# A change to a kernel

A Trainium2 kernel in raw Bass. Each change is traced through the code before it is run; then its result is given, and at the end why.

## The inputs

From the reference program:

~~~python
kernel_name = 'mk_conv_preact_d4_conv_nhwc64_r2_b68665'
~~~

The reference program's inputs, by name, type and shape:

~~~text
x: float32 [1, 256, 256, 32]
L0_conv_src_mask: int32 [1, 256]
L0_conv_norm_scale: float32 [32]
L0_conv_norm_bias: float32 [32]
L0_conv_Wl: float32 [32, 64]
L0_conv_bl: float32 [64]
L0_conv_Wr: float32 [32, 64]
L0_conv_br: float32 [64]
L0_conv_Wlg: float32 [32, 64]
L0_conv_blg: float32 [64]
L0_conv_Wrg: float32 [32, 64]
L0_conv_brg: float32 [64]
L0_conv_Wog: float32 [32, 64]
L0_conv_bog: float32 [64]
L0_conv_out_norm_scale: float32 [64]
L0_conv_out_norm_bias: float32 [64]
L0_conv_Wo: float32 [64, 32]
L0_conv_bo: float32 [32]
L1_conv_src_mask: int32 [1, 256]
L1_conv_norm_scale: float32 [32]
L1_conv_norm_bias: float32 [32]
L1_conv_Wl: float32 [32, 64]
L1_conv_bl: float32 [64]
L1_conv_Wr: float32 [32, 64]
L1_conv_br: float32 [64]
L1_conv_Wlg: float32 [32, 64]
L1_conv_blg: float32 [64]
L1_conv_Wrg: float32 [32, 64]
L1_conv_brg: float32 [64]
L1_conv_Wog: float32 [32, 64]
L1_conv_bog: float32 [64]
L1_conv_out_norm_scale: float32 [64]
L1_conv_out_norm_bias: float32 [64]
L1_conv_Wo: float32 [64, 32]
L1_conv_bo: float32 [32]
L2_conv_src_mask: int32 [1, 256]
L2_conv_norm_scale: float32 [32]
L2_conv_norm_bias: float32 [32]
L2_conv_Wl: float32 [32, 64]
L2_conv_bl: float32 [64]
L2_conv_Wr: float32 [32, 64]
L2_conv_br: float32 [64]
L2_conv_Wlg: float32 [32, 64]
L2_conv_blg: float32 [64]
L2_conv_Wrg: float32 [32, 64]
L2_conv_brg: float32 [64]
L2_conv_Wog: float32 [32, 64]
L2_conv_bog: float32 [64]
L2_conv_out_norm_scale: float32 [64]
L2_conv_out_norm_bias: float32 [64]
L2_conv_Wo: float32 [64, 32]
L2_conv_bo: float32 [32]
L3_conv_W_in: float32 [32, 128]
L3_conv_conv_w: float32 [64, 4]
L3_conv_conv_b: float32 [64]
L3_conv_W_x: float32 [64, 34]
L3_conv_W_dt: float32 [2, 64]
L3_conv_b_dt: float32 [64]
L3_conv_A_log: float32 [64, 16]
L3_conv_D_skip: float32 [64]
L3_conv_W_out: float32 [64, 32]
~~~

## The kernel

This version passes the check below. Parts that the changes do not touch are left out, as marked.

~~~python
from contextlib import ExitStack
import concourse.bass as bass
from concourse import mybir
P = 128
F32 = mybir.dt.float32
BF16 = mybir.dt.bfloat16
I32 = mybir.dt.int32
ALU = mybir.AluOpType
ACT = mybir.ActivationFunctionType
def mamba_layer(nc, shared, dt_dram, out):
    T, N = out.shape[2], out.shape[1]
    DM = 32
    D = 64
    TAPS = 4
    G = 4
    NG = N // G
    SUB = 2
    CHUNKS = NG // SUB
    HALF = SUB * T
    W = 2 * HALF
    DG = 8
    S = 2 * DG
    DA_RING = H_RING = 4
    DTB_RING = 4
    LAG = 3
    with ExitStack() as ctx:
        def sb(name, shape, dt=F32):
            return ctx.enter_context(nc.sbuf_tensor("m_" + name, shape, dt))
        def ps(name, shape, dt=F32):
            return ctx.enter_context(nc.psum_tensor("m_" + name, shape, dt))
        def sem(name):
# ... lines 32 to 38 stand in the diff
        gn_bias = sb("gn_bias", [P, 1])
        (avg, w_in, conv_w, w_z, wx_dt, w_dt, w_bc, w_out, w_skip, vecs, a_log, spread, gather) = (t for t, _ in shared.weights)
        w_conv = sb("w_conv", [P, TAPS // 2, P])
        w_dt2 = sb("w_dt2", [P, P])
# ... lines 43 to 52 stand in the diff
        cs = [sb(f"cs{q}", [P, W]) for q in range(2)]
        dtb = [sb(f"dtb{i}", [P, W]) for i in range(DTB_RING)]
        da = sb("da", [P, DA_RING, 2 * SUB, T])
        hs = sb("hs", [P, H_RING, W])
        gated = sb("gated", [P, W])
        fin = sb("fin", [P, HALF])
        pb = [ps(f"pb{i}", [P, W]) for i in range(2)]
        misc = [ps(f"misc{i}", [P, HALF]) for i in range(2)]
        py = [ps(f"py{q}", [P, HALF]) for q in range(2)]
        zeroed, stat_done, avg_done, gn_log, gn_ready = (
            sem(n) for n in ("zeroed", "stat_done", "avg_done", "gn_log", "gn_ready"))
# ... lines 64 to 66 left out
        with nc.Block() as block:
            @block.scalar
            def _(a):
                a.wait_ge(w_ready, ALL_W)
                nc.scalar.activation(a_neg[:, :], a_log[:, :], ACT.Exp).then_inc(a_exp, 1)
                a.wait_ge(avg_done, 2)
                a.wait_ge(zeroed, 1)
                nc.scalar.activation(gn_scale[:, :], misc[0][:, 1:2], ACT.Ln, bias=eps[:, 0:1]).then_inc(gn_log, 1)
                a.wait_ge(gn_log, 1)
                nc.scalar.activation(gn_scale[:, :], gn_scale[:, :], ACT.Exp, scale=-0.5).then_inc(gn_ready, 1)
                a.wait_ge(wdt_ready, 1)
                nc.scalar.copy(w_dt2[:, :], misc[1][:, 0:P]).then_inc(wdt_copied, 1)
            @block.tensor
            def _(pe):
                pe.wait_ge(w_ready, ALL_W)
                nc.tensor.matmul(misc[1][:, 0:P], wx_dt[:, :], w_dt[:, :], start=True, stop=True).then_inc(wdt_ready, 1)
                pe.wait_ge(stat_done, 1)
                nc.tensor.matmul(misc[0][:, 0:1], avg[:, :], mean_var[:, 0:1], start=True, stop=True).then_inc(avg_done, 1)
                pe.wait_ge(stat_done, 2)
# ... lines 86 to 92 stand in the diff
                nc.vector.memset(da[:, :, :, 0:1], 0.0)
                v.wait_ge(w_ready, ALL_W)
                for t in range(TAPS // 2):
                    nc.vector.tensor_tensor(w_conv[:, t, :], w_in[:, :], conv_w[:, t, :], ALU.mult)
                v.wait_ge(a_exp, 1)
                nc.vector.tensor_scalar(a_neg[:, :], a_neg[:, :], -1.0, None, ALU.mult).then_inc(a_ready, 1)
                nc.vector.bn_aggr(mean_var[:, :], shared.stats[:, :, :]).then_inc(stat_done, 1)
                v.wait_ge(avg_done, 1)
                v.wait_ge(stat_done, 1)
                nc.vector.tensor_tensor(group_dev[:, 0:1], misc[0][:, 0:1], mean_var[:, 0:1], ALU.subtract).then_inc(a_ready, 1)
                v.wait_ge(a_ready, 2)
                nc.vector.scalar_tensor_tensor(group_dev[:, 1:2], group_dev[:, 0:1], group_dev[:, 0:1],
                                               mean_var[:, 1:2], ALU.mult, ALU.add).then_inc(stat_done, 1)
# ... lines 106 to 115 stand in the diff
        misc_used = [sem(f"misc_used{i}") for i in range(2)]
        dt_stored = [sem(f"dt_stored{i}") for i in range(2)]
# ... lines 118 to 158 stand in the diff
                    if kind == NEXT2:
                        pre(k + 2, par, op)
                    elif kind == PRE:
                        pre(k + 1, 1 - par, op)
                    elif kind == OWN:
                        pre(k, par, op)
                    else:
                        post(k - 1, 1 - par, op)
            def chunk(k, par, kinds, first=False, last=False):
                for s in range(S):
                    steps(k, par, s, first, last)
                    share(k, par, kinds, s)
            for k, kinds in ((-2, (NEXT2,)), (-1, (PRE,)), (-1, (NEXT2,))):
# ... lines 172 to 181 stand in the diff
                steps(CHUNKS, 0, "drain", False, False)
            for s in range(S):
                share(CHUNKS, 0, (POST,), s)
        def half(q):
            return slice(q * HALF, (q + 1) * HALF)
        with nc.Block() as block:
            @block.tensor
            def _(pe):
                def pre(k, par, op):
                    if op == "x":
                        for q in range(2):
                            pe.wait_ge(xg_ready, 2 * k + q + 1)
                            if early(k, 1):
                                pe.wait_ge(xg_first, q + 1)
                            if not early(k, 1):
                                pe.wait_ge(misc_used[q], use(k, "x"))
                            for t in range(TAPS // 2):
                                m = nc.tensor.matmul(misc[q][:, :], w_conv[:, t, :], xg[par][:, q, :, t:t + T],
                                                     start=(t == 0), stop=(t == TAPS // 2 - 1))
                            m.then_inc(misc_ready[q], 1)
                    elif op == "z":
                        for q in range(2):
                            pe.wait_ge(misc_used[q], use(k, "z"))
                            nc.tensor.matmul(misc[q][:, :], w_z[:, :], xg[par][0:P // 2, q, :, TAPS - 1:TAPS - 1 + T],
                                             start=True, stop=True).then_inc(misc_ready[q], 1)
                    elif op == "dt":
                        for q in range(2):
                            pe.wait_ge(misc_used[q], use(k, "dt"))
                            nc.tensor.matmul(misc[q][:, :], w_dt2[:, :], act[par][:, half(q)],
                                             start=True, stop=True).then_inc(misc_ready[q], 1)
                    else:
                        b, q = "bc".index(op[0]), int(op[2])
                        for n in range(2):
                            pe.wait_ge(misc_used[n], use(k, op))
                        for n in range(2):
                            rows = slice(D * n, D * n + D)
                            nc.tensor.matmul(misc[n][:, :], w_bc[rows, b, :], act[par][rows, half(q)],
                                             start=True, stop=True).then_inc(misc_ready[n], 1)
                def sum_states(k, par, s):
                    g = S * k + s
                    q, dg = divmod(s, DG)
                    if dg == 0:
                        if not early(k, 1):
# ... lines 225 to 228 left out
                        nc.tensor.matmul(py[q][:, :], w_skip[:, :], act[par][:, half(q)], start=True, stop=False,
                                         skip_group_check=True)
                    pe.wait_ge(hc_ready, g + 1)
                    for n in range(2):
                        m = nc.tensor.matmul(py[q][D * n:D * n + D, :], gather[:, dg, :], hs[:, s % H_RING, half(n)],
                                             start=False, stop=(dg == DG - 1), skip_group_check=True)
                    m.then_inc(hc_used, 1)
                def steps(k, par, s, first, last):
                    if s == "drain":
                        for late in range(S - LAG, S):
                            sum_states(k - 1, 1 - par, late)
                        return
                    g = S * k + s
                    q, dg = divmod(s, DG)
                    if dg == 0:
                        pe.wait_ge(dtx_ready, 2 * k + q + 1)
                    if not (first and s < 2):
                        pe.wait_ge(h_ready, g - 1)
                    for n in range(2):
                        rows = slice(D * n, D * n + D)
                        m = nc.tensor.matmul(pb[s % 2][:, half(n)], spread[rows, dg, :], dtx[par][rows, half(q)],
                                             start=True, stop=True)
                    m.then_inc(b_ready, 1)
                    if s >= LAG:
                        sum_states(k, par, s - LAG)
                    elif not first:
                        sum_states(k - 1, 1 - par, S - LAG + s)
                def post(k, par, op):
                    pe.wait_ge(y_gated, 2 * k + 2)
                    for q in range(2):
# ... lines 259 to 265 stand in the diff
                a.wait_ge(shared.x_in, shared.X_LOADS)
                a.wait_ge(shared.x_in_pool, shared.X_LOADS_POOL)
                def take(k, par, q):
                    a.wait_ge(hc_used, S * k + DG * (q + 1))
                    if q == 0 and not early(k, 1):
                        a.wait_ge(o_ready, k)
                    nc.scalar.copy(gated[:, half(q)], py[q][:, :]).then_inc(y_taken, 1)
                def pre(k, par, op):
                    if op == "take0":
                        take(k, par, 0)
                    elif op in ("xg0", "xg1"):
                        q = int(op[2])
                        rows = slice(2 * DM * q, 2 * DM * q + 2 * DM)
                        if not early(k, 2):
                            a.wait_ge(misc_ready[q], use(k - 2, "z") + 1)
                        for shift in (0,) if early(k, 1) else (0, 2):
                            first = TAPS - 1 - shift
                            m = nc.scalar.activation(
                                xg[par][P // 4 * shift:P // 4 * shift + P // 2, q, :, first:first + T],
# ... lines 285 to 293 stand in the diff
                        for q in range(2):
# ... lines 295 to 303 stand in the diff
                            a.wait_ge(misc_ready[q], use(k, "z") + 1)
# ... lines 305 to 348 stand in the diff
                        if not early(k, 1):
                            a.wait_ge(busy, S * k if q else S * k - DG)
                        for n in range(2):
                            a.wait_ge(misc_ready[n], use(k, op) + 1)
                            nc.scalar.copy(dst[q][:, half(n)], misc[n][:, :]).then_inc(misc_used[n], 1)
                def decay(k, par, s, first):
                    g = S * k + s
                    a.wait_ge(dtb_loaded[s % DTB_RING], 16 * (S // DTB_RING * k + s // DTB_RING + 1))
                    if not (first and s < DA_RING):
                        a.wait_ge(h_ready, g - DA_RING + 1)
                    dg = s % DG
                    nc.scalar.activation(da[:, s % DA_RING, :, 1:T],
                                         dtb[s % DTB_RING][:, :].rearrange("p (r t) -> p r t", t=T)[:, :, 1:T],
                                         ACT.Exp, scale=a_neg[:, dg:dg + 1]).then_inc(da_ready, 1)
                def steps(k, par, s, first, last):
                    if first and s == 0:
                        decay(k, par, 0, True)
                    if s + 1 < S:
                        decay(k, par, s + 1, first)
                    elif not last:
                        decay(k + 1, 1 - par, 0, False)
                def post(k, par, op):
                    if op == "take1":
                        return take(k, par, 1)
                    a.wait_ge(fin_done, k + 1)
# ... lines 374 to 380 stand in the diff
                    if q == 0:
                        v.wait_ge(shared.x_in, shared.X_LOADS)
                        v.wait_ge(shared.x_in_pool, shared.X_LOADS_POOL)
                        v.wait_ge(gn_ready, 2)
# ... lines 385 to 421 stand in the diff
                    if dg == 0:
                        v.wait_ge(misc_used[0], use(k, f"bq{q}") + 1)
                        v.wait_ge(misc_used[1], use(k, f"bq{q}") + 1)
                    v.wait_ge(b_ready, g + 1)
                    nc.vector.tensor_tensor(pb[s % 2][:, :], pb[s % 2][:, :], bs[q][:, :], ALU.mult).then_inc(u_done, 1)
                    v.wait_ge(u_done, g + 1)
                    v.wait_ge(da_ready, g + 1)
                    if not (first and s < H_RING):
                        v.wait_ge(hc_used, g - H_RING + 1)
                    nc.vector.tensor_tensor_scan(hs[:, s % H_RING, :], da[:, s % DA_RING, :, :].rearrange("p r t -> p (r t)"),
                                                 pb[s % 2][:, :], 0.0, ALU.mult, ALU.add).then_inc(h_ready, 1)
                def post(k, par, op):
                    v.wait_ge(o_ready, k + 1)
                    if not early(k, 1):
                        v.wait_ge(stored, 16 * G * k)
                    nc.vector.tensor_tensor(fin[:, :].rearrange("p (n t) -> p n t", n=SUB),
# ... lines 438 to 444 stand in the diff
                    g = S * k + s
                    q, dg = divmod(s, DG)
                    if dg == 0:
                        g_.wait_ge(misc_used[0], use(k, f"cq{q}") + 1)
                        g_.wait_ge(misc_used[1], use(k, f"cq{q}") + 1)
                    g_.wait_ge(h_ready, g + 1)
                    nc.gpsimd.tensor_tensor(hs[:, s % H_RING, :], hs[:, s % H_RING, :], cs[q][:, :],
                                            ALU.mult).then_inc(hc_ready, 1)
                def gate(k, par, q):
                    g_.wait_ge(y_taken, 2 * k + q + 1)
                    g_.wait_ge(misc_used[q], use(k, "z") + 1)
                    nc.gpsimd.tensor_tensor(gated[:, half(q)], gated[:, half(q)], act[par][:, W + q * HALF:W + (q + 1) * HALF],
                                            ALU.mult).then_inc(y_gated, 1)
# ... lines 458 to 480 stand in the diff
                    g = S * k + s
                    q, dg = divmod(s, DG)
                    if s == 0:
                        sp.wait_ge(dt_stored[par], stores_of(k, par))
                    elif not (first and s < DTB_RING):
                        sp.wait_ge(da_ready, g - DTB_RING + 1)
                    rows = dt_dram[par, q, DG * dg:DG * dg + DG, :, :].rearrange("d n c -> d (n c)")
# ... lines 488 to 494 stand in the diff
HID = 64
BAND = 4
TAPS_B = 2 * BAND + 1
UNIT = 512
HALFROWS = 32
UNITS = 16
LAYERS = 3
TRI_W = ("w_r", "w_rg", "w_l", "w_lg", "w_og")
DIAG = HALFROWS * TAPS_B
LROW = 15 * TAPS_B
# ... lines 505 to 507 left out
def triangle_layers(nc, w, scratch, x3, shared):
    left_dram, corner_dram, r_dram, v_dram = scratch
    LEFT = 2 * TAPS_B * HID
    T_RING, G_RING, SQ_RING, W_RING = 6, 4, 4, 3
    with ExitStack() as ctx:
        def sb(name, shape, dt=F32):
            return ctx.enter_context(nc.sbuf_tensor("t_" + name, shape, dt))
# ... lines 515 to 522 left out
        gate = sb("gate", [P, G_RING, UNIT])
# ... lines 524 to 539 left out
        bias, mean_var, group_dev, eps = (small[:, a:b] for a, b in ((0, 5), (5, 7), (7, 9), (9, 11)))
# ... lines 541 to 559 left out
        def tile_rows(t, row):
            return bass.AP(t.tensor, t.offset + row * HID * COLS, [[COLS, P], [2 * HID * COLS, 2], [1, COLS]])
        def pair(t, p):
            return t[2 * C * p:2 * C * p + 2 * C]
        def gate_slot(i):
            if i < G_RING:
                return gate[:, i, :]
# ... lines 567 to 572 left out
        in_block1 = {n: (b, i) for b, blk in enumerate(BLOCKS1) for i, n in enumerate(blk)}
        in_block3 = {n: (b, i) for b, blk in enumerate(BLOCKS3) for i, n in enumerate(blk)}
        TILES = 68
        KINDS = ("c1", "weights", "lt", "bc1", "bc3", "a1", "left", "a3", "gate1", "val1", "v1", "v3", "y1", "y2", "root1", "root3", "band")
        def plan():
            steps = [{k: [] for k in KINDS} for _ in range(90)]
            for n in A3:
                for kind, lag in (("a1", 0), ("gate1", 12), ("val1", 13)):
                    steps[n + lag][kind].append(n)
                steps[max(n // 2 * 2 - 1, 0)]["c1"].append(n)
                steps[n // 2 * 2 + 10]["bc1"].append(n)
                steps[n // 4 * 4 + 4]["v1"].append(n)
                steps[A3_STEP[n]]["a3"].append(n)
                steps[A3_STEP[n // 2 * 2 + 1] + 1]["v3"].append(n)
                steps[A3_STEP[n] + 1]["y1"].append(n)
                steps[A3_STEP[n + 1] + 1 if n + 1 in A3 else A3_STEP[n] + 2]["y2"].append(n)
            for b, blk in enumerate(BLOCKS1):
                steps[blk[-1] + 2]["root1"].append(b)
            steps[3]["weights"].append(0)
            for part, s in enumerate((1, 2, 10, 11, 12)):
                steps[s]["left"].append(part)
            for k in range(3):
                steps[14 + k]["lt"].append(k)
# ... lines 596 to 731 left out
        use, at, release = numbering()
# ... lines 733 to 754 left out
        def tile_free(eng, key):
# ... lines 756 to 759 left out
            if kind == "r":
                eng.wait_ge(tile_stored[at[before]], use[l, "stored", n, p])
            else:
                eng.wait_ge(full[2], use[l, "y1", n])
        X_GROUP = lambda n: 0 if n < 16 else 1 if n < 24 else 2 if n < 28 else 3
        def hand_over(eng, lo, hi, groups=range(COLS // HID), arrived=shared.x_in):
# ... lines 766 to 768 left out
        with nc.Block() as block:
            @block.sync
            def _(sp):
                for part in range(4):
                    o = 16 * COLS * part
                    sp.dma_start(xc[:, BAND + o:BAND + o + 16 * COLS], w["x_cm"][:, o:o + 16 * COLS]).then_inc(x_loaded[part], 16)
                def store_right(l, n):
                    for p in range(2):
                        sp.wait_ge(free[2 + p], use[l, "val", n, p])
# ... lines 778 to 780 left out
                def out_stored(l, q):
                    for slot in range(W_RING):
                        sp.wait_ge(win_stored[slot], use[l, "outs", q][slot])
                def load_out(l, n):
# ... lines 785 to 790 left out
                    for p in range(2):
# ... lines 792 to 796 left out
                        sp.dma_start(tile[:, slot, :].rearrange("q (r k) -> q r k", r=2), src).then_inc(tile_loaded[slot], 16)
                def store_window(l, q):
                    slot = at[l, "chunk", q]
                    t = 2 * q + 1
                    for tt in (t - 1, t):
                        sp.wait_ge(free[band_bank(tt)], use[l, "band", tt])
# ... lines 803 to 812 left out
                def store_x(n):
                    sp.wait_ge(x_done, 2 * UNITS * (LAYERS - 1) + n + 1)
# ... lines 815 to 818 left out
                for l in range(LAYERS):
                    if l > 0:
                        sp.wait_ge(full[3], use[l - 1, "y2", 2 * UNITS - 1])
                        sp.wait_ge(free[3], use[l - 1, "y2", 2 * UNITS - 1])
                    for dst, name in layer_loads:
                        sp.dma_start(dst[tuple(slice(None) for _ in dst.shape)], w[f"l{l}_{name}"]).then_inc(w_loaded, 16)
                    for s, st in enumerate(STEPS):
# ... lines 826 to 832 left out
                        if l == LAYERS - 1:
                            if s == 61:
                                t = TILES - 1
                                sp.wait_ge(full[band_bank(t)], use[l, "band", t])
                                for dst, name in shared.weights:
                                    sp.dma_start(dst[tuple(slice(None) for _ in dst.shape)], w[name]).then_inc(shared.w_in, 16)
# ... lines 839 to 841 left out
                sp.wait_ge(x_stored[3], 16 * 4 * 4)
                hand_over(sp, first_row(28, 0), first_row(16, 1))
            @block.tensor
            def _(pe):
# ... lines 846 to 858 left out
                def bias_columns(l):
                    pe.wait_ge(w_loaded, ALL_W * (l + 1))
                    wait_bank(3, (l, "bias"))
# ... lines 862 to 919 left out
                def project(l, kind, n, mat, first, flip=0):
                    for p in range(2):
                        wait_bank(first + p, (l, kind, n, p))
                    for g in range(4):
# ... lines 924 to 928 left out
                        if g % 2 == 1:
                            m.then_inc(full[first + p], 1)
# ... lines 931 to 937 left out
                def spread_rstd(l, n):
                    rows, i = rstd_rows(l, "root1", n)
# ... lines 940 to 955 left out
                for l in range(LAYERS):
                    prepare(l)
                    for s, st in enumerate(STEPS):
# ... lines 959 to 1021 left out
                        for n in st["bc3"]:
                            rows, i = rstd_rows(l, "root3", n)
# ... lines 1024 to 1029 left out
            def _(a):
# ... lines 1031 to 1038 left out
                def norm_root(l):
# ... lines 1040 to 1043 left out
                    nc.scalar.activation(gn_scale[:, :], bank[1][:, 0:1], ACT.Ln, bias=eps[:, 0:1]).then_inc(free[1], 1)
                    a.wait_ge(free[1], use[l, "dev"])
                    nc.scalar.activation(gn_scale[:, :], gn_scale[:, :], ACT.Exp, scale=-0.5).then_inc(gn_rs, 1)
# ... lines 1047 to 1051 left out
                def root(l, kind, b, rows):
# ... lines 1053 to 1058 left out
                    nc.scalar.activation(rstd[0:rows, k % 2, :], bank[6][0:rows, :], ACT.Ln, bias=eps[0:rows, 1:2]).then_inc(log_done, 1)
                    a.wait_ge(log_done, k)
                    nc.scalar.activation(rstd[0:rows, k % 2, :], rstd[0:rows, k % 2, :], ACT.Exp, scale=-0.5).then_inc(rstd_done, 1)
                def left_side(l, part):
                    for w_ in range(2) if part == 0 else ():
                        a.wait_ge(full[2 + w_], use[l, "ldiag", w_])
                        nc.scalar.activation(xd[:, w_, :], bank[2 + w_][:, 0:DIAG], ACT.Identity, bias=norm_b[:, 0:1])
                        nc.scalar.activation(sd[:, w_, :], bank[2 + w_][:, 0:DIAG], ACT.Square, bias=norm_b[:, 0:1]).then_inc(free[2 + w_], 1)
                    for w_ in range(2) if part == 1 else ():
                        tables(LOGS)
                        a.wait_ge(full[4 + w_], use[l, "lvar", w_])
                        nc.scalar.activation(sd[:, w_, :], bank[4 + w_][:, 0:DIAG], ACT.Ln, bias=eps[:, 1:2]).then_inc(free[4 + w_], 1)
                        a.wait_ge(free[4 + w_], use[l, "lvar", w_])
                        nc.scalar.activation(sd[:, w_, :], sd[:, w_, :], ACT.Exp, scale=-0.5).then_inc(lroot_done, 1)
                    if part in (2, 3):
                        tables(SIGS)
                        a.wait_ge(bias_done, l + 1)
                        for p in range(2):
# ... lines 1077 to 1079 left out
                            nc.scalar.activation(sl[:, p, :], bank[4 + p][:, 0:DIAG], ACT.Sigmoid, bias=bias[:, 2:3]).then_inc(free[4 + p], 1)
# ... lines 1081 to 1092 left out
                def open_gates(l, n):
                    for p in range(2):
# ... lines 1095 to 1097 left out
                        nc.scalar.activation(gate_slot(at[key]), bank[4 + p][:, :], ACT.Sigmoid, bias=bias[:, 4:5]).then_inc(free[4 + p], 1)
                for l in range(LAYERS):
                    norm_root(l)
                    a.wait_ge(free[2], use[l, "shift"])
                    for st in STEPS:
# ... lines 1103 to 1106 left out
                        for n in st["a1"]:
# ... lines 1108 to 1110 left out
                            nc.scalar.activation(xn_unit(n), bank[n % 2][:, :], ACT.Identity, bias=norm_b[:, 0:1]).then_inc(free[n % 2], 1)
# ... lines 1112 to 1131 left out
                        for n in st["gate1"]:
                            tables(SIGS)
                            for p in range(2):
                                key = (l, "sig", n, p)
                                a.wait_ge(full[4 + p], use[l, "gate", n, p])
                                gate_free(key)
                                nc.scalar.activation(gate[:, at[key], :], bank[4 + p][:, :], ACT.Sigmoid, bias=bias[:, 3:4]).then_inc(free[4 + p], 1)
# ... lines 1139 to 1146 left out
            def _(v):
# ... lines 1148 to 1156 left out
                def prepare(l):
# ... lines 1158 to 1162 left out
                    nc.vector.tensor_tensor(group_dev[:, 0:1], bank[0][:, 0:1], mean_var[:, 0:1], ALU.subtract).then_inc(free[0], 1)
                    v.wait_ge(free[0], use[l, "mean"])
                    nc.vector.scalar_tensor_tensor(group_dev[:, 1:2], group_dev[:, 0:1], group_dev[:, 0:1],
                                                   mean_var[:, 1:2], ALU.mult, ALU.add).then_inc(stat_done, 1)
                    v.wait_ge(consts, 16 * len(const_loads))
                    v.wait_ge(gn_rs, l + 1)
                    nc.vector.tensor_scalar(norm_w[:, :], center32[:, :], gn_scale[:, 0:1], None, ALU.mult).then_inc(gn_out, 1)
                    v.wait_ge(full[2], use[l, "shift"])
                    nc.vector.tensor_scalar(norm_b[:, :], bank[2][:, 0:1], -1.0, None, ALU.mult).then_inc(free[2], 1)
                def scale_weights(l):
                    v.wait_ge(w_loaded, ALL_W * (l + 1))
                    v.wait_ge(full[3], use[l, "bias"])
                    nc.vector.tensor_tensor(bias[:, :], bank[3][:, 0:5], vec64[:, 0:5], ALU.add).then_inc(free[3], 1)
                    v.wait_ge(free[3], use[l, "bias"])
# ... lines 1177 to 1180 left out
                    nc.vector.tensor_scalar(w_ob[:, :], w_o[:, :], vec64[:, 6:7], None, ALU.mult).then_inc(mask_done, 1)
                    v.wait_ge(mask_done, l + 1)
                    nc.vector.tensor_scalar(w_o[:, :], w_o[:, :], vec64[:, 5:6], None, ALU.mult).then_inc(w_scaled, 1)
                def left_side(l, part):
                    for w_ in range(2) if part == 1 else ():
                        v.wait_ge(lroot_done, 2 * l + w_ + 1)
                        nc.vector.tensor_tensor(xd[:, w_, :], xd[:, w_, :], sd[:, w_, :], ALU.mult).then_inc(lnorm_done, 1)
# ... lines 1188 to 1203 left out
                    for again in range(2):
                        nc.vector.tensor_tensor(l4, l4, mask_rows[:, :, BAND:BAND + 1].to_broadcast(
                            [P, P, TAPS_B]), ALU.mult).then_inc(l_masked, 1)
                        v.wait_ge(l_masked, 3 * l + 1 + again)
                    nc.vector.tensor_tensor(l4, l4, mask_rows, ALU.mult).then_inc(l_masked, 1)
                def normalize(l, n):
                    b = bc1_bank(n)
                    v.wait_ge(full[b], use[l, "bc1", n])
                    nc.vector.tensor_tensor(xn_unit(n), xn_unit(n), bank[b][:, :], ALU.mult).then_inc(free[b], 1)
                def band(l, t):
# ... lines 1214 to 1218 left out
                    nc.vector.tensor_tensor(vwin[:, slot, UNIT * j:UNIT * j + UNIT].rearrange("p (h k) -> p h k", k=COLS),
                                            bank[b][:, :].rearrange("p (h k) -> p h k", k=COLS),
                                            mask_k[:, :].unsqueeze(1).to_broadcast([P, 2, COLS]), ALU.mult).then_inc(free[b], 1)
                for l in range(LAYERS):
                    prepare(l)
                    for s, st in enumerate(STEPS):
# ... lines 1225 to 1230 left out
                        for n in st["y2"]:
                            v.wait_ge(full[3], use[l, "y2", n])
                            nc.vector.scalar_tensor_tensor(x_unit(n), bank[3][:, :], vec32[:, 2:3], x_unit(n),
                                                           ALU.add, ALU.add).then_inc(free[3], 1)
# ... lines 1235 to 1237 left out
                        for n in st["a3"]:
                            for p in range(2):
# ... lines 1240 to 1242 left out
                                nc.vector.tensor_tensor(tile[:, slot, :], bank[p][:, :], gate_slot(at[l, "open", n, p]),
                                                        ALU.mult).then_inc(free[p], 1)
                        for n in st["val1"]:
                            for p in range(2):
                                key = (l, "r", n, p)
                                v.wait_ge(free[4 + p], use[l, "gate", n, p])
                                v.wait_ge(full[2 + p], use[l, "val", n, p])
                                tile_free(v, key)
                                nc.vector.scalar_tensor_tensor(tile[:, at[key], :], bank[2 + p][:, :], bias[:, 1:2],
                                                               gate[:, at[l, "sig", n, p], :], ALU.add, ALU.mult).then_inc(free[2 + p], 1)
# ... lines 1253 to 1256 left out
                        for n in st["bc3"]:
# ... lines 1258 to 1260 left out
                            nc.vector.tensor_tensor(xn_unit(n), xn_unit(n), bank[b][:, :], ALU.mult).then_inc(free[b], 1)
# ... lines 1262 to 1366 left out
def _layout(f):
# ... lines 1368 to 1390 left out
    for g in range(4):
        p, half = divmod(g, 2)
# ... lines 1393 to 1400 left out
    for layer in range(3):
# ... lines 1402 to 1412 left out
        rows = np.stack([np.concatenate([rows_of(p, half)[w_].reshape(8, 2, 2)[:, odd].reshape(-1)
                                         for w_ in range(2) for odd in range(2) for p in range(2)]) for half in range(2)])
        rows = padded[rows[:, :, None] + np.arange(TAPS_B)]
# ... lines 1416 to 1451 left out
        self.xm = self.big[:, :].rearrange("p (t n) -> p t n", t=ROWS)
# ... lines 1453 to 1483 left out
    dt_dram = nc.dram_tensor("dt_rows", (2, 2, 64, 2, 512), F32, kind="Internal").ap()
# ... lines 1485 to 1487 left out
~~~

## The check

Each version is built for the chip and then run in the instruction-level simulator with its race detector on. The run must end, and the outputs must be finite and agree with the reference within bounds. A version can fail by a data race, a semaphore race, a deadlock, NaN or inf, wrong values, a read of memory that it has not written, or a refusal by the build. The simulator fills memory that was never written with NaN and refuses most reads of bytes that still belong to an earlier tile.

## Change 1, to the kernel above

~~~diff
--- before.py
+++ after.py
@@ -32,7 +32,6 @@
             return ctx.enter_context(nc.semaphore("m_" + name))
         xm = shared.xm
         eps = sb("eps", [P, 1])
-        minus_one = sb("minus_one", [P, 1])
         mean_var = sb("mean_var", [P, 2])
         group_dev = sb("group_dev", [P, 2])
         gn_scale = sb("gn_scale", [P, 1])
@@ -43,10 +42,7 @@
         conv_b, b_dt = (vecs[:, i:i + 1] for i in range(2))
         a_neg = sb("a_neg", [P, DG])
         xg = [sb(f"xg{i}", [P, 2, SUB, TAPS - 1 + T]) for i in range(2)]
-        sp_u = sb("sp_u", [P, W])
         act = [sb(f"act{i}", [P, 2 * W]) for i in range(2)]
-        sp_x = sb("sp_x", [P, W])
-        sp_v = sb("sp_v", [P, W])
         dt = sb("dt", [P, W])
         dtx = [sb(f"dtx{i}", [P, W]) for i in range(2)]
         bs = [sb(f"bs{q}", [P, W]) for q in range(2)]
@@ -86,7 +82,6 @@
                 nc.tensor.matmul(misc[0][:, 1:2], avg[:, :], group_dev[:, 1:2], start=True, stop=True).then_inc(avg_done, 1)
             @block.vector
             def _(v):
-                nc.vector.memset(minus_one[:, :], -1.0)
                 nc.vector.memset(eps[:, :], 1e-5).then_inc(zeroed, 1)
                 for i in range(2):
                     nc.vector.memset(xg[i][:, :, :, 0:TAPS - 1], 0.0)
@@ -106,10 +101,10 @@
                 v.wait_ge(gn_ready, 1)
                 nc.vector.scalar_tensor_tensor(gn_bias[:, :], misc[0][:, 0:1], -1.0, gn_scale[:, :],
                                                ALU.mult, ALU.mult).then_inc(gn_ready, 1)
-        names = ("xg_ready", "xg_first", "sp_abs", "sp_exp", "sp_relu", "sp_ln", "sp_sum", "sp_act_done", "sp_loss", "sp_log", "dt_ready", "dtx_ready",
+        names = ("xg_ready", "xg_first", "dtx_ready",
                  "b_ready", "da_ready", "u_done", "h_ready", "hc_ready", "hc_used",
                  "y_taken", "y_gated", "o_ready", "fin_done", "stored")
-        (xg_ready, xg_first, sp_abs, sp_exp, sp_relu, sp_ln, sp_sum, sp_act_done, sp_loss, sp_log, dt_ready, dtx_ready,
+        (xg_ready, xg_first, dtx_ready,
          b_ready, da_ready, u_done, h_ready, hc_ready, hc_used,
          y_taken, y_gated, o_ready, fin_done, stored) = map(sem, names)
         misc_ready = [sem(f"misc_ready{i}") for i in range(2)]
@@ -118,41 +113,33 @@
         dtb_loaded = [sem(f"dtb_loaded{i}") for i in range(DTB_RING)]
         NEXT2, PRE, OWN, POST = "next2", "pre", "own", "post"
         def early(k, n):
-            return isinstance(k, int) and k < n
-        FIRST_USE = {"x": 0, "dt": 1, "z": 2, "bq0": 3, "cq0": 4}
-        USE = {"x": 0, "bq1": 1, "cq1": 2, "dt": 3, "z": 4, "bq0": 5, "cq0": 6}
+            return k < n
+        FIRST_USE = {op: i for i, op in enumerate(("x", "z", "dt", "bq0", "cq0"))}
+        USE = {op: i for i, op in enumerate(("bq1", "cq1", "x", "z", "dt", "bq0", "cq0"))}
+        OWN_USE = ("bq1", "cq1")
         def use(k, name):
             if early(k, 1) and name in FIRST_USE:
                 return FIRST_USE[name]
-            body = k if name in ("bq1", "cq1") else k - 1
-            if isinstance(k, int) and body == CHUNKS - 1:
-                return len(FIRST_USE) + len(USE) * body + ("bq1", "cq1").index(name)
+            body = k if name in OWN_USE else k - 1
+            if body == CHUNKS - 1:
+                return len(FIRST_USE) + len(USE) * body + OWN_USE.index(name)
             return len(FIRST_USE) + len(USE) * body + USE[name]
         def stores_of(k, par):
             return 16 * k + (16 if par else 32)
         SHARES = {
-            "tensor": {0: [(PRE, "x")], 2: [(OWN, "bq1")], 4: [(OWN, "cq1")], 5: [(PRE, "dt")],
-                       8: [(PRE, "z"), (POST, "out")], 9: [(PRE, "bq0")], 11: [(PRE, "cq0")]},
-            "scalar": {1: [(PRE, "silu_x")], 3: [(OWN, "bq1")], 4: [(POST, "take1")], 5: [(OWN, "cq1")],
-                       6: [(PRE, "dt0"), (PRE, "dt1"), (PRE, "sp_abs")], 7: [(PRE, "sp_exp"), (PRE, "sp_ln"), (PRE, "sp_sum")],
-                       8: [(PRE, "sp_back"), (PRE, "sp_relu")], 9: [(PRE, "silu_z")], 10: [(PRE, "bq0")], 12: [(PRE, "cq0"), (OWN, "take0")],
-                       13: [(NEXT2, "xg0")], 14: [(POST, "store"), (PRE, "dt_rows")], 15: [(NEXT2, "xg1")]},
+            "tensor": {1: [(OWN, "bq1")], 3: [(OWN, "cq1")], 5: [(PRE, "x"), (PRE, "z")], 7: [(PRE, "dt")],
+                       8: [(POST, "out")], 9: [(PRE, "bq0")], 11: [(PRE, "cq0")]},
+            "scalar": {2: [(OWN, "bq1")], 4: [(POST, "take1"), (OWN, "cq1")], 6: [(PRE, "silu")], 8: [(PRE, "dt")], 9: [(PRE, "dt_rows")],
+                       10: [(PRE, "bq0")], 12: [(PRE, "cq0"), (OWN, "take0")], 13: [(NEXT2, "xg0")], 14: [(POST, "store")], 15: [(NEXT2, "xg1")]},
             "vector": {9: [(POST, "out")]},
-            "gpsimd": {5: [(POST, "gate1")], 13: [(OWN, "gate0")], 7: [(PRE, "loss0"), (PRE, "log0")], 8: [(PRE, "dt0"), (PRE, "loss1")],
-                       9: [(PRE, "log1"), (PRE, "dt1")], 10: [(PRE, "dtx0")], 11: [(PRE, "dtx1")]},
+            "gpsimd": {5: [(POST, "gate1")], 9: [(PRE, "dtx0")], 10: [(PRE, "dtx1")], 13: [(OWN, "gate0")]},
             "sync": {},
         }
         FIRST_X = {"vector": {13: [(NEXT2, "xg0")], 15: [(NEXT2, "xg1")]}}
-        FIRST = {
-            "scalar": {1: [(PRE, "silu_x")], 6: [(PRE, "dt0"), (PRE, "dt1"), (PRE, "sp_abs")], 7: [(PRE, "sp_exp"), (PRE, "sp_ln")],
-                       8: [(PRE, "dt_rows")], 9: [(PRE, "silu_z")], 10: [(PRE, "bq0")], 12: [(PRE, "cq0")]},
-            "vector": {7: [(PRE, "sp_sum"), (PRE, "sp_back"), (PRE, "sp_relu"), (PRE, "loss0"), (PRE, "loss1")],
-                       8: [(PRE, "log0"), (PRE, "log1"), (PRE, "dt0"), (PRE, "dt1"), (PRE, "dtx0"), (PRE, "dtx1")]},
-            "gpsimd": {},
-        }
-        def schedule(eng, name, pre, steps, post):
+        FIRST = {"vector": {9: [(PRE, "dtx0"), (PRE, "dtx1")]}, "gpsimd": {}}
+        def schedule(name, pre, steps, post):
             def share(k, par, kinds, s):
-                table = FIRST if kinds == (PRE,) and k == -1 and name in FIRST else FIRST_X if isinstance(k, int) and k == -2 and name in FIRST_X else SHARES
+                table = FIRST if kinds == (PRE,) and k == -1 and name in FIRST else FIRST_X if k == -2 and name in FIRST_X else SHARES
                 for kind, op in table[name].get(s, []):
                     if kind not in kinds:
                         continue
@@ -172,10 +159,8 @@
                 for s in range(S):
                     share(k, k % 2, kinds, s)
             chunk(0, 0, (NEXT2, PRE, OWN), first=True)
-            with eng.Fori(1, CHUNKS - 4, 2) as k:
-                chunk(k, 1, (NEXT2, PRE, OWN, POST))
-                chunk(k + 1, 0, (NEXT2, PRE, OWN, POST))
-            chunk(CHUNKS - 3, 1, (NEXT2, PRE, OWN, POST))
+            for k in range(1, CHUNKS - 2):
+                chunk(k, k % 2, (NEXT2, PRE, OWN, POST))
             chunk(CHUNKS - 2, 0, (PRE, OWN, POST))
             chunk(CHUNKS - 1, 1, (OWN, POST), last=True)
             if name == "tensor":
@@ -259,7 +244,7 @@
                         m = nc.tensor.matmul(py[1][D * q:D * q + D, :], w_out[:, :], gated[:, half(q)],
                                              start=True, stop=True, skip_group_check=True)
                     m.then_inc(o_ready, 1)
-                schedule(pe, "tensor", pre, steps, post)
+                schedule("tensor", pre, steps, post)
             @block.scalar
             def _(a):
                 a.preload_act_table_set("silu_and_others")
@@ -285,9 +270,8 @@
                                 xm[rows, :, bass.ds(SUB * k, SUB)].rearrange("p t n -> p n t"),
                                 ACT.Identity, bias=gn_bias[rows, 0:1], scale=gn_scale[rows, 0:1])
                         m.then_inc(xg_ready, 1)
-                    elif op == "silu_x":
-                        if not early(k, 1):
-                            a.preload_act_table_set("silu_and_others")
+                    elif op == "silu":
+                        a.preload_act_table_set("silu_and_others")
                         if not early(k, 2):
                             a.wait_ge(hc_used, S * (k - 1) - DG + 1)
                             a.wait_ge(dtx_ready, 2 * k - 2)
@@ -295,9 +279,6 @@
                             a.wait_ge(misc_ready[q], use(k, "x") + 1)
                             nc.scalar.activation(act[par][:, half(q)], misc[q][:, :], ACT.Silu,
                                                  bias=conv_b).then_inc(misc_used[q], 1)
-                        a.preload_act_table_set("natural_log_exp_and_others")
-                    elif op == "silu_z":
-                        a.preload_act_table_set("silu_and_others")
                         if not early(k, 2):
                             a.wait_ge(y_gated, 2 * k - 2)
                         for q in range(2):
@@ -305,44 +286,23 @@
                             nc.scalar.activation(act[par][:, W + q * HALF:W + (q + 1) * HALF], misc[q][:, :],
                                                  ACT.Silu).then_inc(misc_used[q], 1)
                         a.preload_act_table_set("natural_log_exp_and_others")
-                    elif op in ("dt0", "dt1"):
-                        q = int(op[2])
-                        a.wait_ge(misc_ready[q], use(k, "dt") + 1)
+                    elif op == "dt":
+                        a.preload_act_table_set("softplus")
                         if not early(k, 1):
-                            a.wait_ge(dt_ready, 2 * k)
-                        nc.scalar.activation(sp_x[:, half(q)], misc[q][:, :], ACT.Identity, bias=b_dt).then_inc(misc_used[q], 1)
+                            a.wait_ge(dtx_ready, 2 * k)
+                            a.wait_ge(dt_stored[1 - par], stores_of(k - 1, 1 - par))
+                        for q in range(2):
+                            a.wait_ge(misc_ready[q], use(k, "dt") + 1)
+                            nc.scalar.activation(dt[:, half(q)], misc[q][:, :], ACT.Softplus, bias=b_dt).then_inc(misc_used[q], 1)
+                        a.preload_act_table_set("natural_log_exp_and_others")
                     elif op == "dt_rows":
-                        a.wait_ge(dt_ready, 2 * k + 2)
-                        if not early(k, 1):
-                            a.wait_ge(da_ready, S * k - DTB_RING + 1)
+                        for q in range(2):
+                            a.wait_ge(misc_used[q], use(k, "dt") + 1)
+                        if not early(k, 2):
+                            a.wait_ge(da_ready, S * (k - 1))
                         for n in range(2):
                             a.dma_start(dt_dram[par, :, :, n, :].rearrange("q d c -> d q c"),
                                         dt[D * n:D * n + D, :].rearrange("d (q c) -> d q c", q=2)).then_inc(dt_stored[par], 16)
-                    elif op == "sp_abs":
-                        for q in range(2):
-                            a.wait_ge(misc_used[q], use(k, "dt") + 1)
-                        if not early(k, 1):
-                            a.wait_ge(sp_loss, 2 * k)
-                        nc.scalar.activation(sp_u[:, :], sp_x[:, :], ACT.Abs).then_inc(sp_abs, 1)
-                    elif op == "sp_exp":
-                        a.wait_ge(sp_abs, k + 1)
-                        nc.scalar.activation(sp_u[:, :], sp_u[:, :], ACT.Exp, scale=-1.0).then_inc(sp_exp, 1)
-                    elif op == "sp_ln":
-                        a.wait_ge(sp_exp, k + 1)
-                        if not early(k, 1):
-                            a.wait_ge(dtx_ready, 2 * k)
-                            a.wait_ge(dt_stored[1 - par], stores_of(k - 1, 1 - par))
-                        nc.scalar.activation(dt[:, :], sp_u[:, :], ACT.Ln, bias=1.0).then_inc(sp_ln, 1)
-                    elif op == "sp_sum":
-                        if not early(k, 1):
-                            a.wait_ge(sp_log, 2 * k)
-                        nc.scalar.activation(sp_v[:, :], sp_u[:, :], ACT.Identity, bias=1.0).then_inc(sp_sum, 1)
-                    elif op == "sp_back":
-                        a.wait_ge(sp_sum, k + 1)
-                        nc.scalar.activation(sp_v[:, :], sp_v[:, :], ACT.Identity, bias=minus_one[:, 0:1]).then_inc(sp_act_done, 1)
-                    elif op == "sp_relu":
-                        a.wait_ge(sp_abs, k + 1)
-                        nc.scalar.activation(sp_x[:, :], sp_x[:, :], ACT.Relu).then_inc(sp_relu, 1)
                     else:
                         dst, busy = ((bs, u_done), (cs, hc_ready))["bc".index(op[0])]
                         q = int(op[2])
@@ -374,7 +334,7 @@
                     for g in range(G):
                         a.dma_start(out[:, bass.ds(SUB * k + g * NG, SUB), :],
                                     fin[DM * g:DM * g + DM, :].rearrange("p (n t) -> p n t", n=SUB)).then_inc(stored, 16)
-                schedule(a, "scalar", pre, steps, post)
+                schedule("scalar", pre, steps, post)
             @block.vector
             def _(v):
                 def first_xg(q):
@@ -385,37 +345,14 @@
                     rows = slice(2 * DM * q, 2 * DM * q + 2 * DM)
                     nc.vector.tensor_scalar(xg[0][P // 2:P, q, :, 1:1 + T], xm[rows, :, 0:SUB].rearrange("p t n -> p n t"),
                                             gn_scale[rows, 0:1], gn_bias[rows, 0:1], ALU.mult, ALU.add).then_inc(xg_first, 1)
-                def first_dt(op):
-                    q = int(op[-1]) if op[-1] in "01" else 0
-                    cols = half(q)
-                    if op == "sp_sum":
-                        v.wait_ge(sp_exp, 1)
-                        nc.vector.tensor_scalar(sp_v[:, :], sp_u[:, :], 1.0, None, ALU.add).then_inc(sp_sum, 1)
-                    elif op == "sp_back":
-                        v.wait_ge(sp_sum, 1)
-                        nc.vector.tensor_scalar(sp_v[:, :], sp_v[:, :], -1.0, None, ALU.add).then_inc(sp_act_done, 1)
-                    elif op == "sp_relu":
-                        v.wait_ge(sp_abs, 1)
-                        nc.vector.tensor_scalar(sp_x[:, :], sp_x[:, :], 0.0, None, ALU.max).then_inc(sp_relu, 1)
-                    elif op[:-1] == "loss":
-                        v.wait_ge(sp_act_done, 1)
-                        nc.vector.tensor_tensor(sp_v[:, cols], sp_v[:, cols], sp_u[:, cols], ALU.subtract).then_inc(sp_loss, 1)
-                    elif op[:-1] == "log":
-                        v.wait_ge(sp_ln, 1)
-                        v.wait_ge(sp_loss, q + 1)
-                        nc.vector.tensor_tensor(dt[:, cols], dt[:, cols], sp_v[:, cols], ALU.subtract).then_inc(sp_log, 1)
-                    elif op[:-1] == "dt":
-                        v.wait_ge(sp_log, q + 1)
-                        v.wait_ge(sp_relu, 1)
-                        nc.vector.tensor_tensor(dt[:, cols], dt[:, cols], sp_x[:, cols], ALU.add).then_inc(dt_ready, 1)
-                    else:
-                        v.wait_ge(dt_ready, q + 1)
-                        nc.vector.tensor_tensor(dtx[0][:, cols], dt[:, cols], act[0][:, cols], ALU.mult).then_inc(dtx_ready, 1)
+                def first_dtx(q):
+                    v.wait_ge(misc_used[q], use(0, "dt") + 1)
+                    nc.vector.tensor_tensor(dtx[0][:, half(q)], dt[:, half(q)], act[0][:, half(q)], ALU.mult).then_inc(dtx_ready, 1)
                 def pre(k, par, op):
                     if op in ("xg0", "xg1"):
                         first_xg(int(op[2]))
                     else:
-                        first_dt(op)
+                        first_dtx(int(op[3]))
                 def steps(k, par, s, first, last):
                     g = S * k + s
                     q, dg = divmod(s, DG)
@@ -438,7 +375,7 @@
                                             py[1][:, :].rearrange("p (n t) -> p n t", n=SUB),
                                             xm[:, :, bass.ds(SUB * k, SUB)].rearrange("p t n -> p n t"),
                                             ALU.add).then_inc(fin_done, 1)
-                schedule(v, "vector", pre, steps, post)
+                schedule("vector", pre, steps, post)
             @block.gpsimd
             def _(g_):
                 def steps(k, par, s, first, last):
@@ -458,23 +395,10 @@
                 def pre(k, par, op):
                     if op == "gate0":
                         return gate(k, par, 0)
-                    q = int(op[-1])
-                    i = 2 * k + q + 1
-                    cols = half(q)
-                    if op[:-1] == "loss":
-                        g_.wait_ge(sp_act_done, k + 1)
-                        nc.gpsimd.tensor_tensor(sp_v[:, cols], sp_v[:, cols], sp_u[:, cols], ALU.subtract).then_inc(sp_loss, 1)
-                    elif op[:-1] == "log":
-                        g_.wait_ge(sp_loss, i)
-                        nc.gpsimd.tensor_tensor(dt[:, cols], dt[:, cols], sp_v[:, cols], ALU.subtract).then_inc(sp_log, 1)
-                    elif op[:-1] == "dt":
-                        g_.wait_ge(sp_log, i)
-                        g_.wait_ge(sp_relu, k + 1)
-                        nc.gpsimd.tensor_tensor(dt[:, cols], dt[:, cols], sp_x[:, cols], ALU.add).then_inc(dt_ready, 1)
-                    else:
-                        g_.wait_ge(dt_ready, i)
-                        nc.gpsimd.tensor_tensor(dtx[par][:, cols], dt[:, cols], act[par][:, cols], ALU.mult).then_inc(dtx_ready, 1)
-                schedule(g_, "gpsimd", pre, steps, lambda k, par, op: gate(k, par, 1))
+                    q = int(op[3])
+                    g_.wait_ge(misc_used[q], use(k, "dt") + 1)
+                    nc.gpsimd.tensor_tensor(dtx[par][:, half(q)], dt[:, half(q)], act[par][:, half(q)], ALU.mult).then_inc(dtx_ready, 1)
+                schedule("gpsimd", pre, steps, lambda k, par, op: gate(k, par, 1))
             @block.sync
             def _(sp):
                 def steps(k, par, s, first, last):
@@ -488,7 +412,7 @@
                     sp.dma_start(dtb[s % DTB_RING][:, :],
                                  bass.AP(rows.tensor, rows.offset, [[0, P // DG], [W, DG], [1, W]])
                                  ).then_inc(dtb_loaded[s % DTB_RING], 16)
-                schedule(sp, "sync", None, steps, None)
+                schedule("sync", None, steps, None)
                 sp.wait_ge(stored, 16 * G * CHUNKS)
 ROWS = COLS = 256
 C = 32
~~~

### Trace

1. Diff, in order.
- Setup: `minus_one`, `sp_u`, `sp_x`, `sp_v` and the memset of `minus_one` go.
- Names: the ten semaphores `sp_*` and `dt_ready` go.
- Tables: `FIRST_USE` becomes x, z, dt, bq0, cq0. `USE` becomes bq1, cq1, x, z, dt, bq0, cq0. SHARES is rescheduled: PE x and z at step 5, dt at 7. ACT has silu at 6, dt at 8, dt_rows at 9 (was 14). Pool has dtx at 9 and 10.
- `FIRST` keeps only vector and gpsimd. The `Fori` becomes a Python loop, and `schedule` loses `eng`.
- ACT: one `silu` op for both halves; `dt` is one Softplus into `dt`. `dt_rows` waits for `misc_used` and `da_ready >= S*(k-1)`, where it had `dt_ready` and `da_ready >= S*k - DTB_RING + 1`.
- Vector and Pool: only the dtx product remains, waiting for `misc_used`.
- Sync: only the `schedule` call changes.

2. Numbering of the misc banks. PE issues in body k: bq1(k), cq1(k), x(k+1), z(k+1), dt(k+1), bq0(k+1), cq0(k+1). For k=0 the uses are 5+0, 5+1, then 5+2 for x(1), 8 for z(1), 9 for dt(1), 10, 11. Body 1 starts at 12 = 5+7. The prologue gives x=0, z=1, dt=2, bq0=3, cq0=4. In the last body, `OWN_USE.index` gives 0 and 1. Issue order and numbers agree, and ACT evacuates in the same order.

3. Can PE at step 5 block ACT at step 6? PE issues x(k+1), then for z waits `misc_used[q] >= use(k,"z")`, which the x silu meets. ACT reaches that silu after decay 7, which needs four scans of this chunk; PE has already issued the B product of step 5. The z silu needs `y_gated` from gate1, at Pool step 5, which needs scan 5. That needs only states 0 and 1 summed, and PE summed state 2 in step 5. The chain ends, so no cycle.

4. Reuse of `act[par]`. The x half waits for `hc_used >= S*(k-1)-DG+1`, past the second skip matmul of chunk k-2, and for `dtx_ready >= 2*k-2`. The z half waits for `y_gated >= 2*k-2`, both gates of k-2. The bq1 and cq1 matmuls of k-2 precede x(k) on PE, whose matmuls complete in order. These are closed.

5. PE dt reads `act[par][:, half(q)]`. Its wait `misc_used[q] >= use(k,"dt")` counts the x silu and the z silu of that q, so the bytes are written. The `xg` rewrite waits for `use(k-2,"z")+1`, and z follows x on PE: good.

6. Buffer `dt`. The Softplus of chunk k waits for `dtx_ready >= 2*k` and `dt_stored[1-par] >= stores_of(k-1, 1-par)`. With two stores of 16 per chunk: k-1=0 gives 32, k-1=1 gives 32, k-1=2 gives 64; all are full counts. Readers of the old values are finished. Dtx and the stores wait for `misc_used[q] >= use(k,"dt")+1`, which the Softplus itself increments. In the prologue the vector `first_dtx` has the same wait, and `int(op[3])` of "dtx0" is 0.

7. DRAM rows `dt_dram[par]`. The store of chunk k overwrites rows that chunk k-2 loaded. `da_ready >= S*(k-1)` means every decay of k-2 ran, each after its `dtb_loaded` wait. Those rows are safe.

8. The removed wait was stronger: `da_ready >= S*k - DTB_RING + 1` = 16k-3. Did another access rest on it? Sync at a chunk's start:
`if s == 0: sp.wait_ge(dt_stored[par], stores_of(k, par))`
`elif not (first and s < DTB_RING): sp.wait_ge(da_ready, g - DTB_RING + 1)`.
At s=0 there is no wait on `da_ready`. The load goes to `dtb[0]`, whose previous occupant is state 12 of the preceding chunk. For k=1, g=16: the slot is free once decay 12 is complete, `da_ready >= 13`. The old `dt_rows(1)` waited for 16-3 = 13 before storing, so `dt_stored[1]` carried that order over.

9. With the new lines for k=1: `early(1, 2)` is true, so `dt_rows(1)` has no `da_ready` wait at all. It is issued at ACT step 9 of body 0, after decay 10 was issued. Decay 12 is issued at ACT step 11. So `dt_stored[1] >= 32` can be reached before decay 12 starts. Sync's last wait before that, at g=15, is `da_ready >= 12`: decays 0 to 11. Nothing else sits between it and the s=0 load. The write of `dtb[0]` for g=16 is therefore unordered with decay 12's read of `dtb[0]`.

10. Is the g=12 load at least finished? Sync never waits for `dtb_loaded`, and decay 12 alone waits for load 12. So loads 12 and 16 can both be in flight into `dtb[0]`; the Trainium skill's DMA page says nothing orders two DMAs except the completion semaphore. Both also raise `dtb_loaded[0]`, on which decay 12 waits for 64. That makes a semaphore race possible beside the data race.

11. Middle trip, k=4: `dt_rows` waits for `da_ready >= 48`, chunk 2 finished. The s=0 load needs `da_ready >= 61`, while the wait at g=63 gave 60. The same gap of one decay occurs in every chunk after the first. Slots 1 to 3 are covered: s=1 at g=17 waits for 14, decay 13 included.

12. Softplus and the table name "softplus": the Trainium skill does not list that set, and whether the builder has it is not shown. The operands (PSUM in, SBUF fp32 out, `[P,1]` bias) are legal for ScalarE. The other removed buffers have no printed remaining use. The Python loop passes plain integers to `bass.ds`.

13. Weighing: numbering, `act`, `dt`, `dt_dram` and progress hold. The lost order is the one `dt_rows` supplied for the reuse of `dtb[0]`. From chunk 1 on, the load overwrites a slot that decay 12 may still read, on any schedule lacking a path between them. The race detector should report it as a data race first; the semaphore form and the unseen Softplus table rank behind.

Verdict before the run: it fails with a data race (chance of passing: 7 in 100).

### Result

The version failed with a data race.

~~~text
RaceCondition: Single-core race (core 0)
WRITE(m_dtb0) without proper synchronization with prior op WRITE(m_dtb0) that updates m_dtb_loaded0 to 64, but this WRITE only waited on m_dtb_loaded0 >= 48. Both are SDMA packets (numbered per (queue, engine) ring, over the whole run, in the order their producers registered them): prior is packets on HWDGE queue of SP (qSPDynamicHW) engines 0,1,2,3,4,5,6,7,8,9,10,11,12,13,14,15 (#681 on engine 0); current is packets on HWDGE queue of SP (qSPDynamicHW) engines 0,1,2,3,4,5,6,7,8,9,10,11,12,13,14,15 (#685 on engine 0): same ring (engine 0), but no packet from #681 up to (not including) #685 carr [cut]
Prior Instruction I-26861 :  SP DMACopy wait:S[m_da_ready]>=9 out=[dt.float32@m_dtb0_set:[[1024, 128], [1, 1], [1, 1024]]] in=[dt.float32@dt_rows_set+98304:[[0, 16], [1024, 8], [1, 1024]]] queue=qSPDynamicHW mode=Copy oob_is_err=True cce_op=AluOpType.bypass single_packet=False ant_dge_precooked=False  update:S[m_dtb_loaded0]+=16
Current Instruction I-26869 :  SP DMACopy wait:S[m_dt_stored1]>=32 out=[dt.float32@m_dtb0_set:[[1024, 128], [1, 1], [1, 1024]]] in=[dt.float32@dt_rows_set+131072:[[0, 16], [1024, 8], [1, 1024]]] queue=qSPDynamicHW mode=Copy oob_is_err=True cce_op=AluOpType.bypass single_packet=False ant_dge_precooked=False  update:S[m_dtb_loaded0]+=16
~~~

## Trying a fix

Steps 8 to 10 found this. Prior I-26861, waiting for m_da_ready >= 9 and raising m_dtb_loaded0 to 64, is load g=12; current I-26869, waiting only for m_dt_stored1 >= 32, is load g=16. The ordering line is cut. Sync's s == 0 branch has to wait for decay 12 itself.

~~~diff
--- before.py
+++ after.py
@@ -407,5 +407,5 @@
                     if s == 0:
                         sp.wait_ge(dt_stored[par], stores_of(k, par))
-                    elif not (first and s < DTB_RING):
+                    if not (first and s < DTB_RING):
                         sp.wait_ge(da_ready, g - DTB_RING + 1)
                     rows = dt_dram[par, q, DG * dg:DG * dg + DG, :, :].rearrange("d n c -> d (n c)")
~~~

At g=16 sync now also waits for da_ready >= 13. Decay 12 follows its own dtb_loaded[0] >= 64 wait, so both the load and the read of the slot are finished. At k=4 the count is 61. ACT issues decay 12 at step 11, ahead of decay(k + 1, 1 - par, 0, False), so no cycle appears. The early dt_rows stays. What remains is a hidden second fault, for example Softplus values or a progress fault in later chunks; that seems unlikely. Chance of passing: 86 in 100.

The patched version passed the check.

The run confirms that the wait for `g - DTB_RING + 1` at `s == 0` ends the reported race, that the check finds no second fault, and that the Softplus results agree within its bounds; the patched version was not run on a chip. It cures the fault. It gives up only the overlap of that first load with decay 12, which the shared slot forbids. Restoring the old wait in `dt_rows` would need that op moved from ACT step 9 to step 11 or later, since ACT itself issues decay 12 in step 11.

## Why change 1 failed

The rule that decides the case is the one of the Trainium skill's DMA page: only a waited completion semaphore orders two DMAs that write the same bytes, even on one queue.

Before the change, `dt_rows` supplied the order: it stood at ACT step 14 and waited for `S * k - DTB_RING + 1` before storing, so `dt_stored` carried decay 12's completion to sync.

A chip has the same unordered writes, and decay 12 may read overwritten rows or accept mixed increments; not run.

The trace in hindsight. The forecast was right. Steps 8 to 10 decided it. The reported pair is the write against write of step 10; step 13 put the read by decay 12 in front, which is the same missing wait.

Step 1 is false in "the ten semaphores `sp_*` and `dt_ready` go": eight `sp_*` names plus `dt_ready` make nine.

The result shows that the build accepted Softplus and its table name, the doubt of step 12. The semaphore race of step 10 is absent from the patched version, because the wait for 13 implies that decay 12 saw 64.

To carry over. When a change moves a store earlier or weakens its wait, check every load that waits only for that store: it may have taken its ring slot's reuse order from the old wait, so compute the slot's last reader at the chunk boundary.
